# A change to a kernel

A Trainium2 kernel in Tile. Each change is traced through the code before it is run; then its result is given, and at the end why.

## The inputs

From the reference program:

~~~python
kernel_name = 'mk_adj_resnorm_d2_adj_512_36f99a'
def setup_inputs(seed: int = 0):
    np.random.seed(seed)
    _w = jnp.asarray
    def _rec_inputs():
        import jax
        import jax.numpy as jnp
        _gk = jax.random.key(seed)
        x = -0.0005207 + 1.001 * jax.random.normal(jax.random.fold_in(_gk, 1), (4096, 512), jnp.float32)
        _a = jax.random.bernoulli(jax.random.fold_in(_gk, 2), 0.000976562, (4096, 4096))
        adj = _a.astype(jnp.int32)
        return x, adj
    x, adj = _rec_inputs()
    def _L0_gnn_setup():
        import jax, jax.numpy as jnp
        import numpy as np
        N = 4096
        F_IN = 512
        F_OUT = 64
        HEADS = 8
        ALPHA = 0.2
        NEG_INF = -9000000000000000.0
        key = jax.random.key(seed)
        k1, k2, k3, k4 = jax.random.split(key, 4)
        x = jax.random.normal(k1, (N, F_IN), dtype=jnp.float32)
        adj = jax.random.randint(k2, (N, N), 0, 2, dtype=jnp.int32)
        limW = 1.414 * float(np.sqrt(6.0 / (F_IN + F_OUT)))
        lima = 1.414 * float(np.sqrt(6.0 / (2 * F_OUT + 1)))
        W = jax.random.uniform(k3, (HEADS, F_IN, F_OUT), minval=-limW, maxval=limW, dtype=jnp.float32)
        a = jax.random.uniform(k4, (HEADS, 2 * F_OUT), minval=-lima, maxval=lima, dtype=jnp.float32)
        return {'x': x, 'adj': adj, 'W': W, 'a': a}
    _L0_gnn_all = _L0_gnn_setup()
    _L0_gnn_in = {k: v for k, v in _L0_gnn_all.items() if k in ('W', 'a', )}
    del _L0_gnn_all
    def _L1_gnn_setup():
        import jax, jax.numpy as jnp
        import numpy as np
        N, D_IN, D_OUT = (8192, 512, 512)
        key = jax.random.key(seed)
        ks = jax.random.split(key, 8)
        scale_in = 1.0 / np.sqrt(D_IN)
        scale_cat = 1.0 / np.sqrt(2 * D_OUT)
        return {'x': jax.random.normal(ks[0], (N, D_IN), dtype=jnp.float32), 'adj': jax.random.randint(ks[1], (N, N), 0, 2, dtype=jnp.int32), 'W_self': jax.random.uniform(ks[2], (D_IN, D_OUT), jnp.float32, -scale_in, scale_in), 'b_self': jax.random.uniform(ks[3], (D_OUT,), jnp.float32, -scale_in, scale_in), 'W_nb': jax.random.uniform(ks[4], (D_IN, D_OUT), jnp.float32, -scale_in, scale_in), 'b_nb': jax.random.uniform(ks[5], (D_OUT,), jnp.float32, -scale_in, scale_in), 'W_comb': jax.random.uniform(ks[6], (2 * D_OUT, D_OUT), jnp.float32, -scale_cat, scale_cat), 'b_comb': jax.random.uniform(ks[7], (D_OUT,), jnp.float32, -scale_cat, scale_cat)}
    _L1_gnn_all = _L1_gnn_setup()
    _L1_gnn_in = {k: v for k, v in _L1_gnn_all.items() if k in ('W_self', 'b_self', 'W_nb', 'b_nb', 'W_comb', 'b_comb', )}
    del _L1_gnn_all
    return {
        "x": x,
        "adj": adj,
        "L0_gnn_W": _L0_gnn_in["W"],
        "L0_gnn_a": _L0_gnn_in["a"],
        "L1_gnn_W_self": _L1_gnn_in["W_self"],
        "L1_gnn_b_self": _L1_gnn_in["b_self"],
        "L1_gnn_W_nb": _L1_gnn_in["W_nb"],
        "L1_gnn_b_nb": _L1_gnn_in["b_nb"],
        "L1_gnn_W_comb": _L1_gnn_in["W_comb"],
        "L1_gnn_b_comb": _L1_gnn_in["b_comb"],
    }
~~~

## The kernel

This version passes the check below. Parts that the changes do not touch are left out, as marked.

~~~python
from contextlib import ExitStack
import concourse.bass as bass
import concourse.tile as tile
from concourse import mybir
from concourse.bass import ts
from concourse.masks import make_identity
from concourse._compat import with_exitstack
F32 = mybir.dt.float32
BF16 = mybir.dt.bfloat16
I8 = mybir.dt.int8
I32 = mybir.dt.int32
AF = mybir.ActivationFunctionType
OP = mybir.AluOpType
AX = mybir.AxisListType
PSUM = bass.MemoryType.PSUM
P = 128
SLOPE = 0.2
EPS = 1e-5
BIG = 1e30
U32 = mybir.dt.uint32
K0 = 3
KH = 2
KS = K0 + KH
KL = 16
KX = KL - K0
GA = 5
G = 4
FMAX = 30.0
SHIFT = 136 * 512
@with_exitstack
def kernel_body(
    ctx: ExitStack,
    tc: tile.TileContext,
    x: bass.AP,
    adj: bass.AP,
    w0: bass.AP,
    a0: bass.AP,
    w_self: bass.AP,
    b_self: bass.AP,
    w_nb: bass.AP,
    b_nb: bass.AP,
    w_comb: bass.AP,
    b_comb: bass.AP,
    out: bass.AP,
):
    nc = tc.nc
    flag_pool = ctx.enter_context(tc.tile_pool(name="flag", bufs=1))
    flag = flag_pool.tile([1, 1], I32, name="flag")
    listed_layers(tc, flag, x, adj, w0, a0, w_self, b_self, w_nb, b_nb, w_comb, b_comb, out)
    fl = nc.values_load(flag[0:1, 0:1])
    with tc.If(fl > 0):
        dense_layers(tc, x, adj, w0, a0, w_self, b_self, w_nb, b_nb, w_comb, b_comb, out)
@with_exitstack
def listed_layers(
    ctx: ExitStack,
    tc: tile.TileContext,
    flag: bass.AP,
    x: bass.AP,
    adj: bass.AP,
    w0: bass.AP,
    a0: bass.AP,
    w_self: bass.AP,
    b_self: bass.AP,
    w_nb: bass.AP,
    b_nb: bass.AP,
    w_comb: bass.AP,
    b_comb: bass.AP,
    out: bass.AP,
):
    nc = tc.nc
    N, FIN = x.shape
    H, _, D = w0.shape
    NB = N // P
# ... lines 74 to 87 stand in the diff
    t1 = tc.dram_tile([N + 2, HD], F32, name="t1")
    const = ctx.enter_context(tc.tile_pool(name="const", bufs=1))
    ps = ctx.enter_context(tc.tile_pool(name="ps", bufs=1, space=PSUM))
    small = ctx.enter_context(tc.tile_pool(name="small", bufs=3))
    ident = const.tile([P, P], F32, name="ident")
    make_identity(nc, ident)
    triu = const.tile([P, P], BF16, name="triu")
    nc.gpsimd.memset(triu, 1.0)
    nc.gpsimd.affine_select(
        out=triu, in_=triu, compare_op=OP.is_gt, fill=0.0, base=0, pattern=[[1, P]],
        channel_multiplier=-1,
    )
    iota = const.tile([P, KH * P + 1], F32, name="iota")
    nc.gpsimd.iota(
        iota, [[1, KH * P + 1]], base=0, channel_multiplier=0,
        allow_small_or_imprecise_dtypes=True,
    )
    pidx = const.tile([P, KH], F32, name="pidx")
    nc.gpsimd.iota(
        pidx, [[P, KH]], base=0, channel_multiplier=1, allow_small_or_imprecise_dtypes=True
    )
    scale = const.tile([P, 1], I32, name="scale")
    nc.gpsimd.iota(scale, [[0, 1]], base=0, channel_multiplier=1)
    nc.vector.tensor_scalar(scale, scale, SEG - 1, None, OP.bitwise_and)
    nc.vector.tensor_scalar(
        scale, scale, float(SHIFT // SC), float(1 << 23), OP.add, OP.mult
    )
    fold = const.tile([P, 2, 32], BF16, name="fold")
    nc.vector.memset(fold, 0.0)
    half = const.tile([P, RG], BF16, name="half")
    nc.vector.tensor_copy(half, scale.bitcast(F32).to_broadcast([P, RG]))
    for sign in (1, -1):
        nc.gpsimd.affine_select(
            out=half, in_=half, compare_op=OP.is_ge, fill=0.0,
# ... lines 122 to 124 left out
    for k in range(2):
        nc.vector.tensor_copy(fold[:, k, k * RG : (k + 1) * RG], half)
    cols = const.tile([P, SC], BF16, name="cols")
    nc.vector.memset(cols, 0.0)
    tmp_cm = tc.tile_pool(name="tmp", bufs=1)
    tmp = tmp_cm.__enter__()
    c_hi = tmp.tile([2, SC], F32, name="c_hi")
    nc.gpsimd.iota(
# ... lines 133 to 135 left out
    c_lo = tmp.tile([2, SC], F32, name="c_lo")
    nc.gpsimd.iota(
# ... lines 138 to 141 left out
    nc.vector.tensor_scalar(isnt, pidx[0:2, 0:1], -1.0, 1.0, OP.mult, OP.add)
    nc.vector.tensor_scalar(c_hi, c_hi, isnt, None, OP.mult)
    nc.vector.scalar_tensor_tensor(
        cols[0:2, :], c_lo, pidx[0:2, 0:1], c_hi, OP.mult, OP.add
    )
    two = const.tile([P, 32], BF16, name="two")
    nc.vector.memset(two, 0.0)
    nc.vector.memset(two[0:2, :], 1.0)
    ones = const.tile([3, P], BF16, name="ones")
    nc.vector.memset(ones, 1.0)
    onec = const.tile([P, 1], F32, name="onec")
    nc.vector.memset(onec, 1.0)
    mhalf = const.tile([P, 1], F32, name="mhalf")
    nc.vector.memset(mhalf, -0.5)
    eps = const.tile([P, 1], F32, name="eps")
    nc.vector.memset(eps, EPS)
    oner = const.tile([1, P], F32, name="oner")
    nc.vector.memset(oner, 1.0)
# ... lines 160 to 166 stand in the diff
        None, OP.add,
    )
    es = const.tile([P, NB, KH, EX], F32, name="es")
    idx = const.tile([P, NB, KS], U32, name="idx")
    deg = const.tile([P, NB], F32, name="deg")
# ... lines 172 to 209 stand in the diff
                bp, lhsT=bcol[:, d : d + 1], rhs=wc[:, d, :], start=(d == 0), stop=(d == FB - 1)
# ... lines 211 to 233 stand in the diff
            nc.gpsimd.tensor_tensor(xacc, xacc, xs[:, b, :], OP.add)
    def transposed(b, wp, tag="tp"):
        tp = ps.tile([P, FB, P], F32, name=tag, bufs=1)
        for c in range(FB):
            nc.tensor.transpose(tp[:, c, :], xs[:, b, ts(c, P)], ident)
# ... lines 239 to 260 stand in the diff
                pm[:, c : c + 1], lhsT=xacc[:, ts(c, P)], rhs=inv_n, start=True, stop=True
# ... lines 262 to 295 stand in the diff
                nc.tensor.matmul(
                    key[ts(t, 32), :],
                    lhsT=two if k == 0 else fold[:, k - 1, :],
                    rhs=cols if k == 0 else ab[t // 2][:, 2 * (t % 2) + k - 1, :],
# ... lines 300 to 339 stand in the diff
        nc.vector.scalar_tensor_tensor(
            L[:, :, 0:KL], nb, float(2 - SHIFT), va, OP.add, OP.mult
# ... lines 342 to 379 stand in the diff
            OP.is_equal,
        )
# ... lines 382 to 388 stand in the diff
        s = pool.tile([P, KH, P], F32, name="own", bufs=4)
        for k in range(KH):
            E = es[:, b, k, :]
            if scaled:
                nc.vector.tensor_scalar(
                    s[:, k, :], iota[:, 1 : P + 1], E[:, KX + 2 : KX + 3],
                    E[:, KX + 1 : KX + 2], OP.is_equal, OP.mult,
                )
            else:
                nc.vector.tensor_scalar(
                    s[:, k, :], iota[:, 1 : P + 1], E[:, KX + 2 : KX + 3], None, OP.is_equal
                )
        return s
    def gather(table, b, gp):
        g = gp.tile([P, KS, TW], F32, name="g")
        for k in range(KS):
            nc.gpsimd.indirect_dma_start(
                out=g[:, k, 0 : table.shape[1]],
                out_offset=None,
                in_=table[:, :],
                in_offset=bass.IndirectOffsetOnAxis(ap=idx[:, b, k : k + 1], axis=0),
            )
        return g
    G0, OWN, ST, E, DN, PR, Y, NM, MV, RS = ({} for _ in range(10))
    def a_owners(b, wp):
        OWN[b] = owners(b, wp)
    def a_owned(b, wp):
        tq = ps.tile([P, KH, P], F32, name="sm", bufs=2)
        for k in range(KH):
            nc.tensor.transpose(tq[:, k, :], OWN[b][:, k, :], ident)
# ... lines 419 to 425 stand in the diff
            lst[:, b, KL + 3 :].unsqueeze(1).to_broadcast([P, K0, H]), OP.add,
        )
        nc.vector.tensor_add(e[:, K0:KS, :], gw[:, K0:KS, :], es[:, b, :, KX + 3 :])
        nc.vector.scalar_tensor_tensor(e, e, SLOPE, e, OP.mult, OP.max)
        nc.scalar.activation(e, e, AF.Exp)
    def a_shared_sum(b):
        DN[b] = ps.tile([P, H], F32, name="sm", bufs=2)
        for k in range(KH):
            nc.tensor.matmul(
                DN[b], lhsT=OWN[b][:, k, :], rhs=E[b][:, K0 + k, :],
                start=(k == 0), stop=(k == KH - 1),
            )
    def a_sum(b, wp):
        pd = DN[b]
        dn = DN[b] = wp.tile([P, H], F32, name="dn", bufs=2)
        nc.vector.tensor_reduce(
            dn, E[b][:, 0:K0, :].rearrange("p k h -> p h k"), AX.X, OP.add
        )
        nc.vector.tensor_add(dn, dn, pd)
        nc.vector.reciprocal(dn, dn)
    def a_reach(b):
        PR[b] = ps.tile([P, KH, H], F32, name="sm", bufs=2)
        for k in range(KH):
            nc.tensor.matmul(
                PR[b][:, k, :], lhsT=ST[b][:, k, :], rhs=DN[b], start=True, stop=True
            )
    def a_normed(b):
        e = E[b]
        nc.vector.tensor_tensor(
            e[:, 0:K0, :], e[:, 0:K0, :], DN[b].unsqueeze(1).to_broadcast([P, K0, H]), OP.mult
# ... lines 456 to 462 stand in the diff
        )
    def a_x(b):
# ... lines 465 to 480 stand in the diff
        bs = small.tile([P, nc.vector.BN_STATS_DIM], F32, name="ln_bs")
        MV[b] = small.tile([P, nc.vector.BN_AGGR_DIM], F32, name="ln_mv")
        nc.vector.bn_stats(bs, y)
        nc.vector.bn_aggr(MV[b], bs)
        RS[b] = small.tile([P, 1], F32, name="ln_rs")
        nc.vector.tensor_scalar(RS[b], MV[b][:, 1:2], EPS, None, OP.add)
        nc.gpsimd.tensor_tensor(RS[b], RS[b], mhalf, OP.pow)
    def a_norm(b):
        nc.vector.tensor_scalar(
            xs[:, b, :], Y[b], MV[b][:, 0:1], RS[b], OP.subtract, OP.mult
        )
    def a_z(b, xT, wp):
        pz = ps.tile([P, HD], F32, name="pw", bufs=2)
        for c in range(FB):
            nc.tensor.matmul(
                pz, lhsT=xT[:, c, :], rhs=m2[:, c, :], start=(c == 0), stop=(c == FB - 1)
            )
# ... lines 498 to 513 stand in the diff
        nc.vector.tensor_add(Y[b], Y[b], g[:, 2, 0:HD])
    def g_self(b, xT, m1):
        NM[b] = ps.tile([P, HD], F32, name="pw" if b % 2 else "nm", bufs=2)
        for c in range(FB):
            nc.tensor.matmul(
                NM[b], lhsT=xT[:, c, :], rhs=m1[:, c, :], start=(c == 0), stop=False
            )
        nc.tensor.matmul(NM[b], lhsT=ones, rhs=b3, start=False, stop=False)
    def g_shared(b, g):
        for k in range(KH):
            nc.tensor.matmul(
                NM[b], lhsT=OWN[b][:, k, :], rhs=g[:, K0 + k, 0:HD],
                start=False, stop=(k == KH - 1),
            )
    def g_moments(b):
        y = Y[b]
        nc.vector.scalar_tensor_tensor(
            y, y, lst[:, b, KL + 1 : KL + 2], NM[b], OP.mult, OP.add
        )
        nc.vector.scalar_tensor_tensor(y, y, 0.0, xs[:, b, :], OP.max, OP.add)
        bs = small.tile([P, nc.vector.BN_STATS_DIM], F32, name="ln_bs")
        MV[b] = small.tile([P, nc.vector.BN_AGGR_DIM], F32, name="ln_mv")
        nc.vector.bn_stats(bs, y)
        nc.vector.bn_aggr(MV[b], bs)
        RS[b] = small.tile([P, 1], F32, name="ln_rs")
        nc.scalar.activation(RS[b], MV[b][:, 1:2], AF.Sqrt, bias=eps)
    def g_norm(b, wp):
        nc.vector.reciprocal(RS[b], RS[b])
        sh = small.tile([P, 1], F32, name="ln_sh")
        nc.vector.tensor_scalar(sh, MV[b][:, 0:1], RS[b], -1.0, OP.mult, OP.mult)
        yo = wp.tile([P, HD + 2 * H], F32, name="row", bufs=2)
        nc.scalar.activation(yo[:, 0:HD], Y[b], AF.Identity, bias=sh, scale=RS[b])
# ... lines 546 to 636 stand in the diff
            G0[i - 1 + GA] = gather(t0, i - 1 + GA, gp)
        if on(i - 1):
            xT = transposed(i - 1, wp)
        if on(i + 1):
            a_normed(i + 1)
            a_weigh(i + 1, slice(2, KS))
            a_x(i + 1)
        if on(i + 2):
            a_weights(i + 2, wp)
        if on(i - 1):
            a_z(i - 1, xT, wp)
        if on(i):
            a_norm(i)
        if on(i + 1):
            a_one(i + 1)
            a_weigh(i + 1, slice(0, 2))
# ... lines 653 to 661 stand in the diff
        if on(i + 1):
            a_shared(i + 1)
        if on(i + 2):
            a_reach(i + 2)
        if i == -2:
            continue
# ... lines 668 to 705 stand in the diff
            g_norm(b - 1, wp)
        if b < NB:
            if b + 2 < NB:
                OWN[b + 2] = owners(b + 2, wp, scaled=True)
            g_moments(b)
            if b + GA - 1 < NB:
                G1[b + GA - 1] = gather(t1, b + GA - 1, gp)
        if b == 4:
            pf = ps.tile([1, 2], F32, name="sm", bufs=2)
            nc.tensor.matmul(pf, lhsT=onec, rhs=bsum[:, 0:2], start=True, stop=True)
            fl = small.tile([1, 2], F32, name="fl", bufs=1)
            nc.vector.tensor_scalar(fl, pf, 0.0, None, OP.not_equal)
            nc.vector.tensor_add(flag, fl[:, 0:1], fl[:, 1:2])
@with_exitstack
def dense_layers(
    ctx: ExitStack,
    tc: tile.TileContext,
    x: bass.AP,
    adj: bass.AP,
    w0: bass.AP,
    a0: bass.AP,
    w_self: bass.AP,
    b_self: bass.AP,
    w_nb: bass.AP,
    b_nb: bass.AP,
    w_comb: bass.AP,
    b_comb: bass.AP,
    out: bass.AP,
):
    nc = tc.nc
    N, FIN = x.shape
    H, _, D = w0.shape
    NB = N // P
    FB = FIN // P
    JC = 1024
    NJ = N // JC
    JB = JC // P
    IG = 512
    NG = N // IG
    IB = IG // P
    D1 = D + 1
    HH = H // 2
    maskT_d = [
        [tc.dram_tile([P, JB, IG], I8, name=f"maskT_{c}_{g}") for g in range(NG)] for c in range(NJ)
    ]
    f2_d = [tc.dram_tile([H, JC], F32, name=f"f2_{c}") for c in range(NJ)]
    ab_d = [tc.dram_tile([2 * H, IG], F32, name=f"ab_{g}") for g in range(NG)]
    dg_d = tc.dram_tile([2 * NB, P], F32, name="dg")
    const = ctx.enter_context(tc.tile_pool(name="const", bufs=1))
    ident = const.tile([P, P], F32, name="ident")
    make_identity(nc, ident)
    identb = const.tile([P, P], BF16, name="identb")
    nc.vector.tensor_copy(identb, ident)
    eps = const.tile([P, 1], F32, name="eps")
    nc.vector.memset(eps, EPS)
    negbig = const.tile([P, 1], F32, name="negbig")
    nc.vector.memset(negbig, -BIG)
    neg1 = const.tile([P, 1], F32, name="neg1")
    nc.vector.memset(neg1, -1.0)
    part = const.tile([P, P], F32, name="part")
    nc.vector.memset(part, 1.0 / P)
    f1 = const.tile([P, NB, H], F32, name="f1")
    f2 = const.tile([P, NB, H], F32, name="f2")
    f2_08 = const.tile([P, NB, H], F32, name="f2_08")
    f2_02 = const.tile([P, NB, H], F32, name="f2_02")
    csum = const.tile([P, H, D1], F32, name="csum")
    def layer_norm(y, dst, small):
        st = small.tile([P, IB, nc.vector.BN_STATS_DIM], F32, name="ln_st")
        mv = small.tile([P, IB, nc.vector.BN_AGGR_DIM], F32, name="ln_mv")
        rs = small.tile([P, IB], F32, name="ln_rs")
# ... lines 776 to 784 left out
    with tc.tile_pool(name="wh", bufs=1) as whp:
        wh = whp.tile([P, NB, H, D1], F32, name="wh")
        nc.vector.memset(wh[:, :, :, D : D + 1], 1.0)
        with (
            tc.tile_pool(name="p0c", bufs=1) as p0c,
            tc.tile_pool(name="p0", bufs=3) as p0,
            tc.tile_pool(name="p0ps", bufs=2, space=PSUM) as ps,
            tc.tile_pool(name="p0cs", bufs=1, space=PSUM) as ps1,
        ):
            w_sb = p0c.tile([P, FB, H, D], F32, name="w_sb")
# ... lines 795 to 798 left out
            cs = [ps1.tile([P, HH * D1], F32, name=f"cs{k}") for k in range(2)]
            for b in range(NB):
                xb = p0.tile([P, FIN], F32, name="xb")
                nc.sync.dma_start(xb, x[ts(b, P), :])
                tp = ps.tile([P, FB, P], F32, name="tp")
                for c in range(FB):
                    nc.tensor.transpose(tp[:, c, :], xb[:, ts(c, P)], ident)
                xT = p0.tile([P, FB, P], F32, name="xT")
                nc.scalar.copy(xT, tp)
                pw = ps.tile([P, H, D], F32, name="pw")
                for c in range(FB):
                    nc.tensor.matmul(
                        pw, lhsT=xT[:, c, :], rhs=w_sb[:, c], start=(c == 0), stop=(c == FB - 1)
                    )
                nc.scalar.copy(wh[:, b, :, 0:D], pw)
                for k, f in ((0, f1), (1, f2)):
                    pr = p0.tile([P, H, D], F32, name="pr")
# ... lines 816 to 840 left out
        with (
            tc.tile_pool(name="p1c", bufs=1) as p1c,
            tc.tile_pool(name="p1b", bufs=2) as p1b,
            tc.tile_pool(name="p1", bufs=3) as p1,
            tc.tile_pool(name="p1ps", bufs=4, space=PSUM) as ps,
            tc.tile_pool(name="p1pt", bufs=2, space=PSUM) as pst,
        ):
            fm = p1c.tile([P, NB, H, NJ], F32, name="fm")
            dgc = p1c.tile([P, NB, NJ], F32, name="dgc")
            for c in range(NJ):
                f2b = p1b.tile([P, H, JC], F32, name="f2b")
                nc.scalar.dma_start(f2b, f2_d[c].partition_broadcast(P))
                for g in range(NG):
                    stage = p1b.tile([P, JB, IG], I8, name="stage")
                    for k in range(IB):
                        b = g * IB + k
                        at = p1.tile([P, JC], I32, name="at", bufs=4)
# ... lines 858 to 862 left out
                        jk = p1.tile([P, JC], BF16, name="jk")
# ... lines 864 to 866 left out
                        tp = ps.tile([P, JB, P], BF16, name="tpm")
# ... lines 868 to 880 left out
            dg = p1c.tile([P, NB], F32, name="dg_c")
# ... lines 882 to 910 left out
        with (
            tc.tile_pool(name="p2m", bufs=6) as pm,
            tc.tile_pool(name="p2b", bufs=2) as pb,
            tc.tile_pool(name="p2e", bufs=5) as pe,
            tc.tile_pool(name="p2s", bufs=2) as sm,
            tc.tile_pool(name="p2ps", bufs=3, space=PSUM) as ps,
            tc.tile_pool(name="p2pt", bufs=2, space=PSUM) as pst,
# ... lines 918 to 966 left out
    with (
        tc.tile_pool(name="p3w", bufs=1) as pw,
        tc.tile_pool(name="p3m", bufs=2) as pm,
        tc.tile_pool(name="p3", bufs=2) as p3,
        tc.tile_pool(name="p3a", bufs=1, space=PSUM) as psa,
        tc.tile_pool(name="p3ps", bufs=2, space=PSUM) as ps,
    ):
# ... lines 974 to 977 left out
        wc = pw.tile([P, 2 * FB, FIN], F32, name="wc")
        nc.scalar.dma_start(wc, w_comb.rearrange("(c p) o -> p c o", p=P))
        bc = pw.tile([P, FIN], F32, name="bc")
# ... lines 981 to 988 left out
        for g in range(NG):
# ... lines 990 to 997 left out
            for c in range(NJ):
                mu = pm.tile([P, JB, IG], I8, name="mu")
                nc.sync.dma_start(mu, maskT_d[c][g])
                mf = pm.tile([P, JB, IG], F32, name="mf")
# ... lines 1002 to 1016 left out
            xT = p3.tile([P, FB, IG], F32, name="x1T", bufs=1)
            for f in range(FB):
                tp = ps.tile([P, IB, P], F32, name="mm")
# ... lines 1020 to 1066 left out
def kernel(**inputs):
# ... lines 1068 to 1074 left out
    for name in _INS:
        a = _np.ascontiguousarray(inputs[name])
        arrays[f"in_{name}_dram"] = a
        args.append(nc.dram_tensor(f"in_{name}_dram", a.shape, _mybir.dt.from_np(a.dtype), kind="ExternalInput").ap())
    for i, (shape, dtype) in enumerate(_OUTS):
        dt = _mybir.dt.from_np(_np.dtype(dtype))
        args.append(nc.dram_tensor(f"out_{i}_dram", shape, dt, kind="ExternalOutput").ap())
# ... lines 1082 to 1086 left out
~~~

## The check

Each version is built for the chip and then run in the instruction-level simulator with its race detector on. The run must end, and the outputs must be finite and agree with the reference within bounds. A version can fail by a data race, a semaphore race, a deadlock, NaN or inf, wrong values, a read of memory that it has not written, or a refusal by the build. The simulator fills memory that was never written with NaN and refuses most reads of bytes that still belong to an earlier tile. Tile gives a tile its slot at its first write; tiles of one tag take their slots in the order in which the code first writes them, while other ready work may be reordered; a deadlock over slots is found when the kernel is built. The race detector takes semaphore waits and drains, with what follows from them, as order. Queue order serves between TensorE's matmuls and transposes, except in the row-tile case below; on another engine it does not order a compute instruction's write after an earlier compute instruction's read, whatever the distance. It also counts as data races, when nothing orders them, two engines on one PSUM bank and 32-partition quadrant, reads included; two matmuls from different row tiles of one tiling mode into one bank and quadrant; and two Pool instructions in which different Q7 cores both read or both write the same 16 partitions, the cores being counted from each operand's start partition. A wait on an engine's compute instruction covers its earlier compute instructions. Most reads of SBUF or PSUM bytes last written under another tensor's name are refused, padding included.

## Change 1, to the kernel above

~~~diff
--- before.py
+++ after.py
@@ -74,14 +74,15 @@
     FB = FIN // P
     HD = H * D
     HH = HD // 2
-    HW = HH + H
-    TW = HD + H
+    FW = H + HD + H
+    HW = FW // 2
+    TW = H + HD
     SEG = 8
     SC = N // SEG
     RG = P // SEG
     NG = P // RG
     NH = 2
-    LW = NB - 2 * G
+    XL = 8
     NC = 32
     EX = KX + 2 + 1 + H
     t0 = tc.dram_tile([N + 2, TW], F32, name="t0")
@@ -160,7 +161,7 @@
     inv_n = const.tile([P, 1], F32, name="inv_n")
     nc.vector.memset(inv_n, 1.0 / N)
     xs = const.tile([P, NB, FIN], F32, name="xs")
-    fmax = const.tile([P, NB], F32, name="fmax")
+    fmax = const.tile([P, NB, 1], F32, name="fmax")
     lst = const.tile([P, NB, KL + 2 + 1 + H], F32, name="lst")
     nc.vector.tensor_scalar(
         lst[:, :, KL + 2 : KL + 3], pidx[:, 0:1].unsqueeze(1).to_broadcast([P, NB, 1]), 1.0,
@@ -172,38 +173,59 @@
     end = const.tile([P, NB], F32, name="end")
     asum = const.tile([P, NB, NH], F32, name="asum")
     m2 = const.tile([P, FB, HD], F32, name="m2")
+    m1 = const.tile([P, FB, HD], F32, name="m1")
     b3 = const.tile([3, HD], BF16, name="b3")
     brow = const.tile([1, HD], F32, name="brow")
     tmp_cm.__exit__(None, None, None)
-    def pads(xa):
-        pad = xa.tile([1, TW], F32, name="pad")
-        nc.vector.memset(pad[:, 0:HD], 0.0)
-        nc.vector.memset(pad[:, HD:TW], -BIG)
-        nc.scalar.dma_start(t0[0:1, :], pad)
-        nc.scalar.dma_start(t1[0:1, :], pad[:, 0:HD])
-        nc.scalar.dma_start(t1[1:2, :], pad[:, 0:HD])
+    def pads(wp):
+        pad = wp.tile([P, FW], F32, name="row", bufs=2)
+        nc.vector.memset(pad[0:1, 0:H], -BIG)
+        nc.vector.memset(pad[0:1, H:FW], 0.0)
+        nc.scalar.dma_start(t0[0:1, :], pad[0:1, 0:TW])
+        nc.scalar.dma_start(t1[0:1, :], pad[0:1, H:TW])
+        nc.scalar.dma_start(t1[1:2, :], pad[0:1, H:TW])
     def load_fold(k, w, fp):
         wr = fp.tile([P, FB, HD], F32, name="wr")
-        nc.scalar.dma_start(wr, w.rearrange("(c p) o -> p c o", p=P))
+        nc.sync.dma_start(wr, w.rearrange("(c p) o -> p c o", p=P))
         wc = fp.tile([P, FB, HD], F32, name="wc")
-        nc.scalar.dma_start(
+        nc.sync.dma_start(
             wc, w_comb[k * HD : (k + 1) * HD, :].rearrange("(c p) o -> p c o", p=P)
         )
-        bcol = fp.tile([P, FB], F32, name="bcol")
+        return wr, wc
+    def load_bias(k, wp):
+        bcol = wp.tile([P, FB], F32, name="bcol", bufs=1)
         with nc.allow_non_contiguous_dma(reason="a vector of 512"):
             nc.scalar.dma_start(bcol, (b_self, b_nb)[k].rearrange("(c p) -> p c", p=P))
-        return wr, wc, bcol
-    def split_bias(fp):
-        bc = fp.tile([1, HD], F32, name="bc")
+        return bcol
+    def split_bias(wp):
+        bc = wp.tile([P, HD], F32, name="y", bufs=2)[0:1, :]
         nc.scalar.dma_start(bc, b_comb.rearrange("(a o) -> a o", a=1))
         nc.vector.tensor_add(brow, brow, bc)
-        bb = fp.tile([1, 3, HD], BF16, name="bb")
         for k in range(3):
-            nc.vector.tensor_copy(bb[:, k, :], brow)
-            nc.vector.tensor_sub(brow, brow, bb[:, k, :])
-            nc.scalar.dma_start(b3[k : k + 1, :], bb[:, k, :])
-    def fold_weights(k, loaded, m, fp):
-        wr, wc, bcol = loaded
+            bb = wp.tile([P, KH * P], F32, name="own", bufs=4)[0:1, :].bitcast(BF16)
+            nc.vector.tensor_copy(bb, brow)
+            nc.vector.tensor_sub(brow, brow, bb)
+            nc.scalar.dma_start(b3[k : k + 1, :], bb)
+    def fold_weights(k, loaded, bcol, m, wp, last=None):
+        wr, wc = loaded
+        def turned(c):
+            tp = ps.tile([P, FB, P], F32, name="nm", bufs=2)
+            for d in range(FB):
+                nc.tensor.transpose(tp[:, d, :], wr[:, c, ts(d, P)], ident)
+            t = wp.tile([P, FB, P], F32, name="xT", bufs=2)
+            nc.scalar.copy(t, tp)
+            return t
+        wT = turned(0)
+        for c in range(FB):
+            nxt = turned(c + 1) if c + 1 < FB else last and last()
+            mp = ps.tile([P, HD], F32, name="pw", bufs=2)
+            for d in range(FB):
+                nc.tensor.matmul(
+                    mp, lhsT=wT[:, d, :], rhs=wc[:, d, :], start=(d == 0), stop=(d == FB - 1)
+                )
+            nc.scalar.copy(m[:, c, :], mp)
+            wT = nxt
+            yield
         bp = ps.tile([1, HD], F32, name="nm", bufs=2)
         for d in range(FB):
             nc.tensor.matmul(
@@ -211,23 +233,8 @@
             )
         if k == 0:
             nc.vector.tensor_add(brow, brow, bp)
-            split_bias(fp)
         else:
-            nc.scalar.copy(brow, bp)
-        wT = fp.tile([P, FB, HD], F32, name="wT")
-        for d in range(FB):
-            tp = ps.tile([P, FB, P], F32, name="nm", bufs=2)
-            for c in range(FB):
-                nc.tensor.transpose(tp[:, c, :], wr[:, c, ts(d, P)], ident)
-            nc.scalar.copy(wT[:, d, :], tp.rearrange("p c i -> p (c i)"))
-        for c in range(FB):
-            mp = ps.tile([P, HD], F32, name="pw", bufs=2)
-            for d in range(FB):
-                nc.tensor.matmul(
-                    mp, lhsT=wT[:, d, ts(c, P)], rhs=wc[:, d, :],
-                    start=(d == 0), stop=(d == FB - 1),
-                )
-            nc.scalar.copy(m[:, c, :], mp)
+            nc.vector.tensor_copy(brow, bp)
     def load_x(b, xacc):
         if b < NB:
             nc.sync.dma_start(xs[:, b, :], x[ts(b, P), :])
@@ -239,22 +246,20 @@
         t = wp.tile([P, FB, P], F32, name="xT", bufs=2)
         nc.scalar.copy(t, tp)
         return t
-    def node_block(b, xT, w_sb, wp):
-        wh = wp.tile([P, HD + 2 * H], F32, name="row", bufs=2)
-        for k in range(2):
-            pw = ps.tile([P, HW], F32, name="pw", bufs=2)
-            for c in range(FB):
-                nc.tensor.matmul(
-                    pw, lhsT=xT[:, c, :], rhs=w_sb[:, c, k, :], start=(c == 0), stop=(c == FB - 1)
-                )
-            nc.scalar.copy(wh[:, k * HH : (k + 1) * HH], pw[:, 0:HH])
-            nc.vector.tensor_copy(wh[:, HD + k * H : HD + (k + 1) * H], pw[:, HH:HW])
-        nc.scalar.dma_start(t0[2 + b * P : 2 + (b + 1) * P, :], wh[:, 0:TW])
-        nc.vector.tensor_copy(lst[:, b, KL + 3 :], wh[:, TW : TW + H])
+    def node_half(b, k, xT, w_sb, row):
+        pw = ps.tile([P, HW], F32, name="pw", bufs=2)
+        for c in range(FB):
+            nc.tensor.matmul(
+                pw, lhsT=xT[:, c, :], rhs=w_sb[:, c, k * HW : (k + 1) * HW],
+                start=(c == 0), stop=(c == FB - 1),
+            )
+        nc.vector.tensor_copy(row[:, k * HW : (k + 1) * HW], pw)
+    def node_rest(b, row):
+        nc.vector.tensor_copy(lst[:, b, KL + 3 :], row[:, TW:FW])
         nc.vector.tensor_reduce(
-            fmax[:, b : b + 1], wh[:, HD : HD + 2 * H], AX.X, OP.max, apply_absolute_value=True
-        )
-    def mean_row(w_sb, xacc, xa):
+            fmax[:, b, 0:1], row[:, 0:H], AX.X, OP.max, apply_absolute_value=True
+        )
+    def mean_row(w_sb, xacc, wp):
         pm = ps.tile([P, FB], F32, name="sm", bufs=2)
         for c in range(FB):
             nc.tensor.matmul(
@@ -262,34 +267,42 @@
             )
         xm = small.tile([P, FB], F32, name="xm", bufs=1)
         nc.vector.tensor_copy(xm, pm)
-        mr = xa.tile([1, TW], F32, name="mr")
+        mr = wp.tile([P, HD], F32, name="y", bufs=2)
+        mf = small.tile([1, H], F32, name="mf", bufs=1)
         for k in range(2):
             pq = ps.tile([1, HW], F32, name="sm", bufs=2)
             for c in range(FB):
                 nc.tensor.matmul(
-                    pq, lhsT=xm[:, c : c + 1], rhs=w_sb[:, c, k, :],
+                    pq, lhsT=xm[:, c : c + 1], rhs=w_sb[:, c, k * HW : (k + 1) * HW],
                     start=(c == 0), stop=(c == FB - 1),
                 )
-            nc.vector.tensor_copy(mr[:, k * HH : (k + 1) * HH], pq[:, 0:HH])
+            nc.vector.tensor_copy(
+                mr[0:1, k * HH : (k + 1) * HH], pq[:, (1 - k) * H : (1 - k) * H + HH]
+            )
             if k == 0:
-                nc.vector.tensor_copy(mr[:, HD:TW], pq[:, HH:HW])
-        nc.scalar.dma_start(t0[1:2, :], mr)
+                nc.vector.tensor_copy(mf, pq[:, 0:H])
+        nc.scalar.dma_start(t0[1:2, 0:H], mf)
+        nc.scalar.dma_start(t0[1:2, H:TW], mr[0:1, :])
     loads, masks, keys, kks = {}, {}, {}, {}
     def load_adj(b, ap):
         if b < NB:
             for h in range(NH):
-                at = loads[b, h] = ap.tile([P, NG // NH, SC], I32, name="at", bufs=3)
+                at = loads[b, h] = ap.tile([P, NG // NH, SC], I32, name="at", bufs=4)
                 r = b * P + h * (P // NH)
                 nc.sync.dma_start(
                     at, adj[r : r + P // NH, :].rearrange("(j r) (s c) -> (r s) j c", r=RG, s=SEG)
                 )
     def mask_adj(b, h, ap):
+        if b == NB:
+            return
         ab = masks[b, h] = ap.tile([P, NG // NH, SC], BF16, name="ab", bufs=3)
         nc.scalar.activation(
             ab, loads.pop((b, h)), AF.Relu, accum_out=asum[:, b, h : h + 1]
         )
-    def fold_adj(b, ap):
-        key = keys[b] = ps.tile([P, SC], F32, name="key", bufs=1)
+    def fold_adj(b, dp):
+        key = keys[b] = ps.tile(
+            [P, SC], F32, name=("key", "nm")[b % 2], bufs=(1, 2)[b % 2]
+        )
         ab = [masks.pop((b, h)) for h in range(NH)]
         for k in range(3):
             for t in range(P // 32):
@@ -300,40 +313,39 @@
                     start=(k == 0), stop=(k == 2), tile_position=(0, 32 * t),
                 )
         if b % G == 0:
-            kks[b // G] = ap.tile([P, G, 3, NC], F32, name="kk", bufs=2)
+            kks[b // G] = dp.tile([P, G, 3, NC], F32, name="kk", bufs=2)
     def max_keys(b):
         kk = kks[b // G][:, b % G, 0, :]
         key = keys.pop(b)
         for q in range(4):
             nc.vector.max(kk[:, q * 8 : (q + 1) * 8], key[:, ts(q, P)])
-    def decode(b0, ap):
+    def decode(b0, dp, wp):
         bs = slice(b0, b0 + G)
         kk = kks.pop(b0 // G)
         for k in range(2):
-            top = ap.tile([P, G, NC], I32, name="top", bufs=1)
+            top = dp.tile([P, G, NC], I32, name="top", bufs=1)
             nc.vector.tensor_scalar(
                 top, kk[:, :, k, :].bitcast(I32), -(1 << 23), None, OP.bitwise_and
             )
             nc.vector.tensor_sub(kk[:, :, k + 1, :], kk[:, :, k, :], top.bitcast(F32))
-        yield
         kf = kk.rearrange("p g a c -> p (g a c)")
-        ki = ap.tile([P, G * 3 * NC], I32, name="ki", bufs=1)
+        ki = dp.tile([P, G * 3 * NC], I32, name="ki", bufs=1)
         nc.vector.tensor_copy(ki, kf)
         nc.vector.tensor_scalar(ki, ki, SC - 1, None, OP.bitwise_and)
-        ke = ap.tile([P, G * 3 * NC], I32, name="ke", bufs=1)
+        ke = dp.tile([P, G * 3 * NC], I32, name="ke", bufs=1)
         nc.vector.tensor_scalar(ke, kf.bitcast(I32), 23, None, OP.logical_shift_right)
-        kj = ap.tile([P, G, 3 * NC], F32, name="kj", bufs=1)
+        kj = dp.tile([P, G, 3 * NC], F32, name="kj", bufs=1)
         nc.vector.scalar_tensor_tensor(
             kj.rearrange("p g c -> p (g c)"), ke, float(SC), ki, OP.mult, OP.add
         )
         yield
-        nb = ap.tile([P, G, KL], F32, name="nb", bufs=1)
+        nb = dp.tile([P, G, KL], F32, name="nb", bufs=1)
         for g in range(G):
             nc.vector.max(nb[:, g, 0:8], kj[:, g, :])
             nc.vector.match_replace(kj[:, g, :], nb[:, g, 0:8], kj[:, g, :], 0.0)
             nc.vector.max(nb[:, g, 8:16], kj[:, g, :])
         yield
-        va = ap.tile([P, G, KL], F32, name="va", bufs=1)
+        va = dp.tile([P, G, KL], F32, name="va", bufs=1)
         nc.vector.tensor_scalar(va, nb, float(SHIFT), None, OP.is_ge)
         nc.vector.tensor_reduce(deg[:, bs], va, AX.X, OP.add)
         L = lst[:, bs, :]
@@ -342,38 +354,39 @@
         )
         nc.vector.tensor_scalar(L[:, :, 0:1], L[:, :, 0:1], 1.0, None, OP.max)
         nc.vector.tensor_scalar(idx[:, bs, 0:K0], L[:, :, 0:K0], float(N + 1), None, OP.min)
-        nx = ap.tile([P, G], BF16, name="nx", bufs=1)
+        nx = dp.tile([P, G], BF16, name="nx", bufs=1)
         nc.vector.tensor_scalar(nx, deg[:, bs], float(K0), 0.0, OP.subtract, OP.max)
+        yield
         po = ps.tile([P, G], F32, name="sm", bufs=2)
         nc.tensor.matmul(po, lhsT=triu, rhs=nx, start=True, stop=True)
         nc.vector.tensor_copy(L[:, :, KL], po)
         nc.vector.tensor_add(end[:, bs], L[:, :, KL], nx)
-        dg = ap.tile([P, G], F32, name="dg", bufs=1)
+        dg = dp.tile([P, G], F32, name="dg", bufs=1)
         nc.vector.tensor_scalar(dg, deg[:, bs], 1.0, None, OP.max)
         nc.vector.reciprocal(L[:, :, KL + 1], dg)
+        sts = []
+        for b in range(b0, b0 + G):
+            lt = wp.tile([P, KH * P], F32, name="st", bufs=2)
+            nc.vector.tensor_scalar(lt, iota[:, 0 : KH * P], end[:, b : b + 1], None, OP.is_lt)
+            st = wp.tile([P, KH * P], F32, name="own", bufs=4)
+            nc.vector.scalar_tensor_tensor(
+                st, iota[:, 0 : KH * P], lst[:, b, KL : KL + 1], lt, OP.is_ge, OP.mult
+            )
+            sts.append(st)
         yield
         pe = ps.tile([P, G, KH, EX], F32, name="sm", bufs=2)
         for g in range(G):
-            b = b0 + g
-            lt = ap.tile([P, KH * P], F32, name="lt", bufs=1)
-            nc.vector.tensor_scalar(lt, iota[:, 0 : KH * P], end[:, b : b + 1], None, OP.is_lt)
-            st = ap.tile([P, KH * P], F32, name="st", bufs=2)
-            nc.vector.scalar_tensor_tensor(
-                st, iota[:, 0 : KH * P], lst[:, b, KL : KL + 1], lt, OP.is_ge, OP.mult
-            )
             for k in range(KH):
                 nc.tensor.matmul(
-                    pe[:, g, k, :], lhsT=st[:, ts(k, P)], rhs=lst[:, b, K0:],
+                    pe[:, g, k, :], lhsT=sts[g][:, ts(k, P)], rhs=lst[:, b0 + g, K0:],
                     start=True, stop=True,
                 )
-            if g % 2:
-                yield
         nc.vector.tensor_copy(es[:, bs], pe)
-        kx = ap.tile([P, G, KH], F32, name="kx", bufs=1)
+        kx = dp.tile([P, G, KH], F32, name="kx", bufs=1)
         nc.vector.tensor_tensor(
             kx, pidx.unsqueeze(1).to_broadcast([P, G, KH]), es[:, bs, :, KX], OP.subtract
         )
-        jk = ap.tile([P, G * KH, KX], F32, name="jk", bufs=1)
+        jk = dp.tile([P, G * KH, KX], F32, name="jk", bufs=1)
         nc.vector.tensor_tensor(
             jk, iota[:, 0:KX].unsqueeze(1).to_broadcast([P, G * KH, KX]),
             kx.rearrange("p g k -> p (g k)").unsqueeze(2).to_broadcast([P, G * KH, KX]),
@@ -382,7 +395,7 @@
         nc.vector.tensor_mul(
             jk, jk, es[:, bs].rearrange("p g k c -> p (g k) c")[:, :, 0:KX]
         )
-        jx = ap.tile([P, G, KH], F32, name="jx", bufs=1)
+        jx = dp.tile([P, G, KH], F32, name="jx", bufs=1)
         nc.vector.tensor_reduce(jx.rearrange("p g k -> p (g k)"), jk, AX.X, OP.add)
         nc.vector.tensor_scalar(idx[:, bs, K0:KS], jx, float(N + 1), None, OP.min)
     def owners(b, pool, scaled=False):
@@ -419,7 +432,7 @@
         ST[b] = wp.tile([P, KH, P], F32, name="st", bufs=2)
         nc.scalar.copy(ST[b], tq)
     def a_weights(b, wp):
-        gw = G0[b][:, :, HD:TW]
+        gw = G0[b][:, :, 0:H]
         e = E[b] = wp.tile([P, KS, H], F32, name="e", bufs=3)
         nc.vector.tensor_tensor(
             e[:, 0:K0, :], gw[:, 0:K0, :],
@@ -456,7 +469,7 @@
         )
         nc.vector.tensor_mul(e[:, K0:KS, :], e[:, K0:KS, :], PR[b])
     def a_weigh(b, sl):
-        gv = G0[b][:, sl, 0:HD].rearrange("p k (h d) -> p k h d", h=H)
+        gv = G0[b][:, sl, H:TW].rearrange("p k (h d) -> p k h d", h=H)
         nc.vector.tensor_tensor(
             gv, gv, E[b][:, sl].unsqueeze(3).to_broadcast([P, sl.stop - sl.start, H, D]),
             OP.mult,
@@ -465,16 +478,16 @@
         NM[b] = ps.tile([P, HD], F32, name="nm", bufs=2)
         nc.tensor.matmul(NM[b], lhsT=ident, rhs=xs[:, b, :], start=True, stop=False)
     def a_one(b):
-        nc.tensor.matmul(NM[b], lhsT=ident, rhs=G0[b][:, 2, 0:HD], start=False, stop=False)
+        nc.tensor.matmul(NM[b], lhsT=ident, rhs=G0[b][:, 2, H:TW], start=False, stop=False)
     def a_shared(b):
         for k in range(KH):
             nc.tensor.matmul(
-                NM[b], lhsT=OWN[b][:, k, :], rhs=G0[b][:, K0 + k, 0:HD],
+                NM[b], lhsT=OWN[b][:, k, :], rhs=G0[b][:, K0 + k, H:TW],
                 start=False, stop=(k == KH - 1),
             )
     def a_two(b, wp):
         Y[b] = wp.tile([P, HD], F32, name="y", bufs=2)
-        nc.vector.tensor_add(Y[b], G0[b][:, 0, 0:HD], G0[b][:, 1, 0:HD])
+        nc.vector.tensor_add(Y[b], G0[b][:, 0, H:TW], G0[b][:, 1, H:TW])
     def a_moments(b):
         y = Y[b]
         nc.vector.tensor_add(y, y, NM[b])
@@ -498,16 +511,6 @@
         z = wp.tile([P, HD + 2 * H], F32, name="row", bufs=2)
         nc.scalar.copy(z[:, 0:HD], pz)
         nc.scalar.dma_start(t1[2 + b * P : 2 + (b + 1) * P, :], z[:, 0:HD])
-    def gather(table, b, gp):
-        g = gp.tile([P, KS, TW], F32, name="g")
-        for k in range(KS):
-            nc.gpsimd.indirect_dma_start(
-                out=g[:, k, 0 : table.shape[1]],
-                out_offset=None,
-                in_=table[:, :],
-                in_offset=bass.IndirectOffsetOnAxis(ap=idx[:, b, k : k + 1], axis=0),
-            )
-        return g
     def g_adds(b, g, wp):
         Y[b] = wp.tile([P, HD], F32, name="y", bufs=2)
         nc.vector.tensor_add(Y[b], g[:, 0, 0:HD], g[:, 1, 0:HD])
@@ -546,91 +549,98 @@
         nc.sync.dma_start(out[ts(b, P), :], yo[:, 0:HD])
     ctx.enter_context(tc.manual_schedule())
     wp = ctx.enter_context(tc.tile_pool(name="work", bufs=1))
+    dp = ctx.enter_context(tc.tile_pool(name="decode", bufs=1, side="right"))
     ap_cm = tc.tile_pool(name="lists", bufs=1, side="right")
     ap = ap_cm.__enter__()
-    xa_cm = tc.tile_pool(name="xa", bufs=1)
-    xa = xa_cm.__enter__()
+    xa = ctx.enter_context(tc.tile_pool(name="xa", bufs=1))
     xacc = xa.tile([P, FIN], F32, name="xacc")
     nc.gpsimd.memset(xacc, 0.0)
-    w_sb = xa.tile([P, FB, 2, HW], F32, name="w_sb")
+    w_sb = xa.tile([P, FB, FW], F32, name="w_sb")
     with tc.tile_pool(name="wa", bufs=1) as wa:
         arow = wa.tile([1, H, 2, D], F32, name="arow")
         nc.scalar.dma_start(arow, a0.rearrange("h (k d) -> h k d", k=2).unsqueeze(0))
         for h in range(H):
-            nc.sync.dma_start(
-                w_sb[:, :, h // 4, (h % 4) * D : (h % 4 + 1) * D],
-                w0[h].rearrange("(c p) o -> p c o", p=P),
+            nc.scalar.dma_start(
+                w_sb[:, :, H + h * D : H + (h + 1) * D], w0[h].rearrange("(c p) o -> p c o", p=P)
             )
         loaded = load_fold(1, w_nb, wa)
-        for b in range(2):
-            load_x(b, xacc)
+        load_x(0, xacc)
+        load_x(1, xacc)
         load_adj(0, ap)
         load_x(2, xacc)
         load_x(3, xacc)
         load_adj(1, ap)
-        load_x(4, xacc)
-        load_x(5, xacc)
-        pads(xa)
+        for b in range(4, XL):
+            load_x(b, xacc)
+        bcol = load_bias(1, wp)
+        pads(wp)
+        av = []
         for k in range(2):
-            av = ps.tile([P, H, D], F32, name="nm", bufs=2)
-            nc.tensor.matmul(av, lhsT=oner, rhs=arow[:, :, 1 - k, :], start=True, stop=True)
-            for c in range(FB):
-                pr = wa.tile([P, 2, HH], F32, name="pr", bufs=2)
-                nc.vector.tensor_mul(
-                    pr, w_sb[:, c, :, 0:HH], av.rearrange("p (a h) d -> p a (h d)", a=2)
-                )
-                nc.vector.tensor_reduce(
-                    w_sb[:, c, k, HH:HW], pr.rearrange("p a (h d) -> p (a h) d", d=D), AX.X,
-                    OP.add,
-                )
-        fold_weights(1, loaded, m2, wa)
-    for h in range(NH):
-        mask_adj(0, h, ap)
-    asked, done = 1, 0
-    xT = transposed(0, wp)
+            av.append(ps.tile([P, H, D], F32, name=("key", "sm")[k], bufs=(1, 2)[k]))
+            nc.tensor.matmul(av[k], lhsT=oner, rhs=arow[:, :, 1 - k, :], start=True, stop=True)
+        for a in range(2):
+            for k in range(2):
+                for c in range(FB):
+                    pr = wa.tile([P, H // 2, D], F32, name="pr", bufs=2)
+                    cs = slice(H + a * HH, H + (a + 1) * HH)
+                    nc.vector.tensor_mul(
+                        pr, w_sb[:, c, cs].rearrange("p (h d) -> p h d", d=D),
+                        av[k][:, a * 4 : a * 4 + 4, :],
+                    )
+                    f = k * TW + a * 4
+                    nc.vector.tensor_reduce(w_sb[:, c, f : f + 4], pr, AX.X, OP.add)
+        last = {}
+        def first():
+            last["xT"] = transposed(0, wp)
+        pieces = fold_weights(1, loaded, bcol, m2, wp, first)
+        for c in range(FB):
+            next(pieces)
+            if c >= 2:
+                mask_adj(0, c - 2, ap)
+        next(pieces, None)
+    fp = ctx.enter_context(tc.tile_pool(name="fold", bufs=1))
+    xT = last["xT"]
+    row, lists = None, []
     for b in range(NB):
-        load_x(b + 6, xacc)
+        load_x(b + XL, xacc)
+        load_adj(b + 2, ap)
+        if b == NB - 2:
+            loaded = load_fold(0, w_self, fp)
+            bcol = load_bias(0, wp)
+        for p in lists:
+            next(p, None)
+        mask_adj(b + 1, 0, ap)
         nxt = transposed(b + 1, wp) if b + 1 < NB else None
-        upto = LW * (b + 1) // NB
-        if upto > done:
-            fold_adj(done, ap)
-            load_adj(done + 2, ap)
-            mask_adj(asked, 0, ap)
-        node_block(b, xT, w_sb, wp)
+        if b > 0:
+            nc.scalar.dma_start(t0[2 + (b - 1) * P : 2 + b * P, :], row[:, 0:TW])
+        mask_adj(b + 1, 1, ap)
+        row = wp.tile([P, FW], F32, name="row", bufs=2)
+        node_half(b, 0, xT, w_sb, row)
+        fold_adj(b, dp)
+        max_keys(b)
+        node_half(b, 1, xT, w_sb, row)
+        node_rest(b, row)
         xT = nxt
-        if upto > done:
-            mask_adj(asked, 1, ap)
-            asked += 1
-            max_keys(done)
-            done += 1
-            if done % G == 0:
-                for _ in decode(done - G, ap):
-                    pass
-        if b == NB - 3:
-            mean_row(w_sb, xacc, xa)
-    xa_cm.__exit__(None, None, None)
-    gp = ctx.enter_context(tc.tile_pool(name="gat", bufs=GA))
+        if b % G == G - 1:
+            lists = [*lists[-1:], decode(b + 1 - G, dp, wp)]
+        if b == NB - 4:
+            mean_row(w_sb, xacc, wp)
+    nc.scalar.dma_start(t0[2 + (NB - 1) * P : 2 + NB * P, :], row[:, 0:TW])
+    ap_cm.__exit__(None, None, None)
+    gp = ctx.enter_context(tc.tile_pool(name="gat", bufs=GA, side="right"))
     for b in range(GA - 1):
         G0[b] = gather(t0, b, gp)
-    def next_list():
-        b = counters["done"]
-        fold_adj(b, ap)
-        load_adj(b + 2, ap)
-        if counters["asked"] < NB:
-            for h in range(NH):
-                mask_adj(counters["asked"], h, ap)
-            counters["asked"] += 1
-        max_keys(b)
-        counters["done"] += 1
-    counters = {"done": done, "asked": asked}
-    for _ in range(G):
-        next_list()
-    for _ in decode(LW, ap):
-        pass
-    pieces = iter(())
+    pieces = fold_weights(0, loaded, bcol, m1, wp)
+    for k in range(5):
+        for p in lists:
+            next(p, None)
+        next(pieces, None)
+    split_bias(wp)
+    for b in range(2):
+        a_owners(b, wp)
+    def on(b):
+        return 0 <= b < NB
     for i in range(-2, NB + 2):
-        def on(b):
-            return 0 <= b < NB
         if on(i):
             a_moments(i)
         if i >= 0 and on(i - 1 + GA):
@@ -653,9 +663,7 @@
             a_two(i + 1, wp)
         if on(i + 2):
             if i == -2:
-                a_owners(0, wp)
                 a_owned(0, wp)
-                a_owners(1, wp)
                 a_owned(1, wp)
             a_shared_sum(i + 2)
             a_sum(i + 2, wp)
@@ -668,38 +676,30 @@
         if on(i + 3):
             a_owners(i + 3, wp)
             a_owned(i + 3, wp)
-        if 0 <= i and i % 2 == 0 and counters["done"] < NB:
-            next_list()
-            if counters["done"] == NB:
-                pieces = decode(NB - G, ap)
-        elif i >= 0:
-            next(pieces, None)
-        if i == 18:
-            ap_cm.__exit__(None, None, None)
-            mp = ctx.enter_context(tc.tile_pool(name="m1", bufs=1, side="right"))
-            m1 = mp.tile([P, FB, HD], F32, name="m1")
-            fp_cm = tc.tile_pool(name="fold1", bufs=1, side="right")
-            fp = fp_cm.__enter__()
-            loaded = load_fold(0, w_self, fp)
+        if i >= NB - 1 and i - NB + 1 < 2:
+            g_self(i - NB + 1, transposed(i - NB + 1, wp, "key"), m1)
     G1 = {b: gather(t1, b, gp) for b in range(GA - 1)}
     for b in range(2):
         OWN[b] = owners(b, wp, scaled=True)
-    fold_weights(0, loaded, m1, fp)
-    xT = transposed(0, wp)
-    fp_cm.__exit__(None, None, None)
-    bad = small.tile([P, 2, NB], F32, name="bad", bufs=1)
+    xT = transposed(2, wp)
+    bad = small.tile([P, 3, NB], F32, name="bad", bufs=1)
     bsum = small.tile([P, 4], F32, name="bsum", bufs=1)
-    nc.vector.tensor_scalar(bad[:, 0, :], end, float(KH * P), None, OP.is_gt)
-    nc.vector.tensor_scalar(bad[:, 1, :], fmax, FMAX, None, OP.is_gt)
+    nc.vector.tensor_reduce(
+        bad[:, 0, :], lst[:, :, KL + 3 :], AX.X, OP.max, apply_absolute_value=True
+    )
+    nc.vector.tensor_scalar(bad[:, 0, :], bad[:, 0, :], FMAX, None, OP.is_gt)
+    nc.vector.tensor_scalar(bad[:, 1, :], fmax[:, :, 0], FMAX, None, OP.is_gt)
+    nc.vector.tensor_scalar(bad[:, 2, :], end, float(KH * P), None, OP.is_gt)
     nc.vector.tensor_reduce(bsum[:, 0:1], bad.rearrange("p a b -> p (a b)"), AX.X, OP.add)
     nc.vector.tensor_reduce(bsum[:, 2:3], asum.rearrange("p a b -> p (a b)"), AX.X, OP.add)
     nc.vector.tensor_reduce(bsum[:, 3:4], deg, AX.X, OP.add)
     nc.vector.tensor_sub(bsum[:, 1:2], bsum[:, 2:3], bsum[:, 3:4])
     for b in range(NB + 1):
+        if b + 2 < NB:
+            nxt = transposed(b + 3, wp, "key" if b % 2 else "tp") if b + 3 < NB else None
+            g_self(b + 2, xT, m1)
+            xT = nxt
         if b < NB:
-            nxt = transposed(b + 1, wp, "key" if b % 2 else "tp") if b + 1 < NB else None
-            g_self(b, xT, m1)
-            xT = nxt
             g_shared(b, G1[b])
             g_adds(b, G1[b], wp)
         if b > 0:
~~~

### Trace

1. The diff, hunk by hunk.
- Widths: `FW`=528, `HW`=264, `TW`=520. A table row is now H scores, then HD values. `XL`=8, `LW` is gone.
- `fmax` becomes [P, NB, 1].
- `m1` moves to `const`. `pads`, `split_bias` and the bias columns use `wp` tags `row`, `y`, `own` and `bcol`. `fold_weights` becomes a generator on `nm`, `xT` and `pw`.
- `node_half`/`node_rest` replace `node_block`, and `mean_row` uses `y` and `mf`.
- `at` has 4 bufs. `key` alternates between tags `key` and `nm`.
- `decode` uses pool `dp`, with `sts` in `own`, `lt` in `st`, and moved yields.
- Readers of G0 shift to `0:H` and `H:TW`. The second `gather` goes.
- Driver: one adjacency block per trip, `xa` stays open, `fp` and `gp` are new, and `g_self` runs two blocks ahead. `bad` gets three rows.

2. Columns. `f = k * TW + a * 4` writes columns 0–7 for k=0 (from `arow[:, :, 1]`) and 520–527 for k=1. The values sit at 8–519. Every column of `w_sb` is therefore written before `node_half` reads it. Half 0 is 0–263, half 1 is 264–527, and together they fill `row`. `lst` takes `row[:, TW:FW]`, the k=1 score, as the old `wh[:, TW : TW + H]` was. The table score is `0:H`, which `a_weights` now reads. `a_weigh`, `a_one`, `a_shared` and `a_two` all use `H:TW`. The t1 gather still fills `0:512`, which `g_adds` and `g_shared` read.

3. Does `mean_row` slice correctly? For k=0, `pq[:, 8:264]` holds values 0–255. For k=1, `pq[:, 0:256]` holds values 256–511, and `mf` is `pq[:, 0:H]` at k=0. Only row 0 of `mr` is written, and `mr[0:1, :]` is all that is read. It runs at b=28; `load_x(b + XL)` reached block 31 at b=23, so `xacc` is complete.

4. Pad rows: columns 0–7 are -BIG and 8–527 are zero. t0 row 0 takes 0–519; t1 rows 0 and 1 take `H:TW`, 512 zeros. All of those bytes are written by the two memsets.

5. `fold_weights`: `turned(c)` transposes `wr[:, c, ts(d, P)]`, so `wT[:, d, :]` is [d, i], the right stationary operand for rows of block c. Slots of `xT` (2): turned(2) takes turned(0)'s, whose matmuls precede it. At c=3 `first` puts block 0's transpose in turned(2)'s slot, read at c=2. There are four yields, and a fifth `next(pieces, None)` runs the bias part. k=1 copies `brow` first and k=0 adds later, so `brow` is defined. The second use gets exactly five calls from `range(5)`.

6. `ab` has 3 slots. Is there a cycle? Tiles are written (0,0), (0,1), (1,0), and then (1,1) wants the slot of (0,0). Its reader is `fold_adj(0)`, which the code places after `mask_adj(b + 1, 1, ap)`. ScalarE stalls there. TensorE before that point needs `transposed(1)`, `node_half(0, 0)` and the `key` bank. Block 0's `xT` was copied earlier, and `tp` was freed by that copy. `node_half` is now evacuated by VectorE, and nothing TensorE needs before the fold waits on a later ScalarE instruction. `fold_adj(0)` runs and releases the slot.
For trip b, the tile (b+1,1) waits on `fold_adj(b)`. That needs `key` or `nm` from trip b-2, read by `max_keys`, and `pw` from trip b-1, both on VectorE. `row(b)` needs the store of row b-2, queued on ScalarE in trip b-1, ahead of the stall. At b=31 `mask_adj` returns at once. The wait graph is acyclic.

7. `at`: four tiles are filled by blocks 0 and 1. `load_adj(2)` at b=0 reuses slots read by `mask_adj(0, *)`, already issued. In general block b+2 reuses block b, masked in trip b-1 or in the prologue.

8. Decode pieces: four yields mean five calls. Group 0 is created at b=3, gets calls at b=4–7, then the fifth at b=8, because `lists[-1:]` keeps it. That call precedes group 1's first. `kj` and `nb` of group 0 are finished by then. `sts` fill four `own` slots at b=7 and are read at b=8; the next four come at b=11. `nx` is written in piece 3 and read in piece 4. At the end, group 6 has had four calls and group 7 none; `range(5)` finishes both. `idx` rows 0–3 exist long before the first gathers.

9. `own` afterwards: the last four `sts` are read at k=4, then three `bb` tiles, then `a_owners` 0 and 1. `bb` is 256 F32 viewed as 512 BF16, matching HD; each is written before the subtract and the DMA. That the bitcast doubles the width is what the line needs; the Trainium skill does not say how the builder spells it.

10. PSUM tags: tp 1, key 1, nm 2, pw 2, sm 2 make 8 banks. `av` takes `key` and `sm` at 2048 bytes each. `pw` at 264 F32 fits one bank, consistent with the one-bank rule the Trainium skill gives on its PSUM page. `pr` multiplies one PSUM input with SBUF, which is legal on VectorE.

11. `g_self` ahead: at i=31, NM[0] takes `nm` from NM[30], read at i=30. At i=32, NM[1] takes `pw` after `a_z(31)`, in the slot of `a_z(30)`. At b=0, `g_self(2)` takes NM[31]'s `nm`, read by `a_moments(31)`. At b=2, `g_self(4)` wants NM[0]'s, read by `g_moments(0)` in trip 0. At b=29, `g_self(31)` is the last. The open accumulations sit in separate banks. `m1` and `b3` are complete before i=31, and xs block 0 was normalised at i=0.

12. Space, in bytes per partition at 32-byte padding. `const` 99904, flag 32, `small` about 896, `wp` 19136, `xa` 10496: 130464. Prologue: plus `wa` 22528, `dp` 9248, `ap` 45056 = 207296. Late: plus `fp` 16384, `dp` 9248, `gp` 52000 = 208096. The SBUF page of the Trainium skill gives about 208 KiB, so about 4,700 remain. The same addition for the earlier version's peak (`const` 91712, lists 49184, `gp` 52000 and the rest) comes to about 212672, so the new peak is lower. Pools close in stack order: `wa` before `fp` on the left, `ap` before `gp` on the right.

13. Overflow flag: `fmax` now covers only the table scores; `bad[:, 0, :]` covers the other scores from `lst`. All three rows are written before the sum over 96 columns.

14. Weighing: no step leads to a failure. The riskiest new access is the fourth `ab` tile, written before the fold that frees its slot; TensorE reaches `fold_adj(b)` without a later ScalarE instruction. Remaining doubt lies in the widening bitcast and the slot order. The forecast is a pass.

Verdict before the run: it passes the check (chance of passing: 86 in 100).

### Result

The version passed the check. It also gave the right result on a Trainium2 chip.

## Why change 1 passed

A near version deadlocked:

~~~text
DeadlockException: Deadlock detected!
Tile own_2773 (needed by I-2774, InstTensorScalarPtr from kernel.py::372) is waiting for a slot of tag 'own' (without tag= or offset=, a tile's tag is its name) of pool 'work' (bufs=4); all of that tag's slots are held by own_2689, own_2748, own_2765, own_2769.
If the tiles on a line above must be live at the same time, raise bufs= for their tag or give some of them another tag.
  line 1087, in kernel: with _tile.TileContext(nc) as tc:
~~~

From that version to this one:

~~~diff
--- before.py
+++ after.py
@@ -632,10 +632,8 @@
         G0[b] = gather(t0, b, gp)
     pieces = fold_weights(0, loaded, bcol, m1, wp)
-    for k in range(3):
+    for k in range(5):
         for p in lists:
             next(p, None)
-        next(pieces)
-    for p in pieces:
-        pass
+        next(pieces, None)
     split_bias(wp)
     for b in range(2):
@@ -679,7 +677,4 @@
             a_owners(i + 3, wp)
             a_owned(i + 3, wp)
-        if i >= 0:
-            for p in lists:
-                next(p, None)
         if i >= NB - 1 and i - NB + 1 < 2:
             g_self(i - NB + 1, transposed(i - NB + 1, wp, "key"), m1)
~~~

Each `decode` fills four `own` tiles (`sts.append(st)`) in its fourth call and reads them only in its fifth, so it needs all four slots of `own` at once. After the block loop group 7 has had no call. Here `for k in range(5):` makes all five before `split_bias` and `a_owners`: the four tiles are written at k=3 and read by TensorE at k=4, before any `OWN` tile exists.

The near version stopped at `range(3)` and resumed group 7 inside the attention loop. Its fourth call then falls at the end of i=0, after `a_owners(3)`. `OWN[0]` and `OWN[1]` have had their last reads, but `OWN[2]` is read by `a_shared(2)` at i=1 and `OWN[3]` at i=2. Two slots are free for four tiles. The third, `own_2773`, waits at the `st` instruction. The held tiles are likely `OWN[2]`, `OWN[3]` and the first two `st` tiles. The `st` tiles wait for the fifth call, at i=1, and `a_shared(2)` waits for `a_weigh(2)`, which is behind the stalled VectorE instruction.

The rule comes from the message and the check: a tile waits until one of its tag's `bufs` slots is released, and tiles of one tag are first written in code order.

The trace in hindsight. Steps 8 and 9 decided it: `range(5)` finishes both groups, and the last four `sts` are read at k=4, ahead of `bb` and `a_owners`. Step 14 ranked the fourth `ab` tile as riskiest; the near run shows `own` was the tighter place. Step 6's "`key` or `nm` from trip b-2" is false for `nm`: it has two slots, used in the block loop only by odd blocks, so from b=5 the earlier holder is block b-4. Step 12's "about 212672" recounts to 212768 by the same method; the new peak is still lower. Step 1 calls `gp` new, but the earlier version had the same pool `gat`; only its side and its place changed. Step 9 rests on a guess about the bitcast. The pass settles for this version that the bitcast builds and that the slot order and space hold.

To carry over. When a generator whose pieces hold every slot of a tag between two calls is moved among code using the same tag, place each call by hand and count the tiles still awaiting a read at the filling call.
